# A change to a kernel

A Trainium2 kernel in Tile for eight cores. Each change is traced through the code before it is run; then its result is given, and at the end why.

## The inputs

From the reference program:

~~~python
kernel_name = 'mk_sandwich_d1_jaxref_r4_ffcc90'
~~~

The reference program's inputs, by name, type and shape, before any split over the cores:

~~~text
L0_attn_x: bfloat16 [4, 512, 512]
L0_attn_wq: bfloat16 [2048, 512]
L0_attn_wk: bfloat16 [512, 512]
L0_attn_wv: bfloat16 [512, 512]
L0_attn_wo: bfloat16 [512, 2048]
L0_attn_q_norm_w: bfloat16 [2048]
L0_attn_k_norm_w: bfloat16 [512]
L0_ffn_gate_w: bfloat16 [1408, 512]
L0_ffn_up_w: bfloat16 [1408, 512]
L0_ffn_down_w: bfloat16 [512, 1408]
L0_ffn_gate_s: bfloat16 [1408]
L0_ffn_up_s: bfloat16 [1408]
L0_ffn_down_s: bfloat16 [512]
~~~

## The kernel

This version passes the check below.

~~~python
import numpy as np
import concourse.bass as bass
import concourse.tile as tile
from concourse import mybir
from concourse.kernels.custom_comms.operand import get_peer_info
from concourse.libnrt import ArmIdentity
from concourse.masks import make_identity
BF = mybir.dt.bfloat16
F32 = mybir.dt.float32
ALU = mybir.AluOpType
ACT = mybir.ActivationFunctionType
ENG = mybir.EngineType
AX = mybir.AxisListType
GROUPS = [list(range(8))]
JS = ("core_a", "core_b")
ALL = ("core_a", "core_b", "hbm")
NH = 32
ND = 4
NV = NH - ND
def decay_tables():
    s = np.arange(128)[:, None, None]
    off = np.array([0, 128, 256])[None, :, None]
    slope = (2.0 ** (-0.25 * np.arange(ND, NH)))[None, None, :]
    return np.exp(slope * (s - off - 64.0)).astype(np.float32)
def input_shard_spec():
    return {
        "L0_attn_x": (JS, None, None),
        "L0_attn_wq": (JS, "hbm"),
        "L0_attn_wk": (JS, "hbm"),
        "L0_attn_wv": (JS, "hbm"),
        "L0_attn_wo": ("hbm", JS),
        "L0_ffn_gate_w": (ALL, None),
        "L0_ffn_up_w": (ALL, None),
        "L0_ffn_gate_s": (ALL,),
        "L0_ffn_up_s": (ALL,),
        "L0_ffn_down_w": (ALL, None),
        "L0_ffn_down_s": (ALL,),
    }
def kernel(tc, ins, outs):
    with (
        tc.sbuf_pool(name="const", bufs=1) as cp,
        tc.sbuf_pool(name="work", bufs=4) as wp,
        tc.psum_pool(name="ps", bufs=4) as pp,
        tc.manual_schedule(),
    ):
        body(tc, ins, outs, cp, wp, pp)
def body(tc, ins, outs, cp, wp, pp):
    nc = tc.nc
    out = outs[0]
    X = ins["L0_attn_x"]
    par = nc.sync.partition_id() % 2
    def bank(dtype=F32, cols=512, tag="s"):
        return pp.tile([128, cols], dtype, name="ps" + tag, tag=tag, bufs=4 if tag == "s" else 2)
    ident = cp.tile([128, 128], BF, name="ident")
    make_identity(nc, ident[:])
    ones = cp.tile([128, 128], BF, name="ones")
    nc.vector.memset(ones[:], 1.0)
    junk_in = cp.tile([128, 512], BF, name="junk_in", tag="junk")
    nc.vector.memset(junk_in[:], 0.0)
    mhalf = cp.tile([128, 4], F32, name="mhalf")
    nc.vector.memset(mhalf[:], -0.5)
    blk = cp.tile([128, 2], BF, name="blk")
    nc.vector.memset(blk[:], 0.0)
    for h in range(2):
        nc.vector.memset(blk[64 * h:64 * h + 64, h:h + 1], 1.0)
    wk_n = cp.tile([128, 256], BF, name="wk_n")
    nc.scalar.dma_start(out=wk_n[:], in_=ins["L0_attn_wk"][:, :])
    xs = cp.tile([128, 4, 512], BF, name="xs")
    nc.sync.dma_start(
        out=xs[:, 0:2, :],
        in_=X[0, bass.ds((1 - par) * 128, 256), :].rearrange("(t p) d -> p t d", p=128))
    nc.sync.dma_start(out=xs[:, 2, :], in_=X[0, bass.ds((3 - par) * 128, 128), :])
    nc.sync.dma_start(out=xs[:, 3, :], in_=X[0, bass.ds(par * 128, 128), :])
    wq_n = cp.tile([128, 4, 256], BF, name="wq_n")
    wq_v = ins["L0_attn_wq"].rearrange("(h r d) m -> h d r m", h=2, r=4)
    for h in range(2):
        nc.scalar.dma_start(out=wq_n[64 * h:64 * h + 64], in_=wq_v[h])
    wv_n = cp.tile([128, 256], BF, name="wv_n")
    nc.scalar.dma_start(out=wv_n[:], in_=ins["L0_attn_wv"][:, :])
    ftab = nc.inline_tensor(decay_tables(), name="decays")
    fac = cp.tile([128, 3, NV], F32, name="fac")
    nc.sync.dma_start(out=fac[:], in_=ftab[:, :, :])
    warm = cp.tile([128, 1], F32, name="warm")
    nc.scalar.activation(warm[:], mhalf[:, 0:1], ACT.Exp)
    qn = cp.tile([32, 2, 64], BF, name="qn")
    kn = cp.tile([8, 2, 64], BF, name="kn")
    nc.sync.dma_start(
        out=qn[:], in_=ins["L0_attn_q_norm_w"].rearrange("(h o d) -> h o d", o=1, d=64)
        .to_broadcast([32, 2, 64]))
    nc.sync.dma_start(
        out=kn[:], in_=ins["L0_attn_k_norm_w"].rearrange("(h o d) -> h o d", o=1, d=64)
        .to_broadcast([8, 2, 64]))
    table = nc.inline_tensor(
        np.stack([np.zeros((128, 1)), np.ones((128, 1))]).astype(np.float32), name="parity")
    flag = cp.tile([128, 1], F32, name="flag")
    wo_n = cp.tile([128, 2, 512], BF, name="wo_n")
    gun = [cp.tile([88, 2, 512], BF, name=f"{nm}n") for nm in ("gate", "up")]
    sbc = [cp.tile([128, 176], BF, name=f"{nm}c") for nm in ("gate", "up")]
    dn = cp.tile([64, 1408], BF, name="dn", tag="dn")
    dc = cp.tile([128, 64], BF, name="dc")
    def late_loads(after):
        first = nc.sync.dma_start(
            out=wo_n[:], in_=ins["L0_attn_wo"].rearrange("(t p) c -> p t c", p=128))
        tc.add_manual_dep(
            first.ins, after.ins.name,
            mybir.DependencyInfo(mybir.DependencyClass.Sync, mybir.DependencyReason.DATA),
            reason="loads behind the gather")
        for i, nm in enumerate(("gate", "up")):
            nc.sync.dma_start(
                out=gun[i][:], in_=ins[f"L0_ffn_{nm}_w"].rearrange("(t p) d -> p t d", t=2))
            nc.sync.dma_start(
                out=sbc[i][:],
                in_=ins[f"L0_ffn_{nm}_s"].rearrange("(o p) -> o p", o=1).to_broadcast([128, 176]))
        nc.sync.dma_start(out=dn[:], in_=ins["L0_ffn_down_w"][:, :])
        nc.sync.dma_start(
            out=dc[:], in_=ins["L0_ffn_down_s"].rearrange("(o p) -> o p", o=1).to_broadcast([128, 64]))
        nc.sync.dma_start(
            out=flag[:], in_=table[bass.ds(par, 1), :, :].rearrange("a p o -> (a p) o"))
    sk = cp.tile([128, 256], BF, name="sk")
    sq = cp.tile([128, 1024], BF, name="sq")
    sv = cp.tile([128, 256], BF, name="sv")
    so = cp.tile([128, 1024], BF, name="so")
    sgu = cp.tile([128, 8, 176], BF, name="sgu")
    sd = cp.tile([128, 704], BF, name="sd")
    gk = cp.tile([128, 8, 256], BF, name="gk", tag="gk")
    gq = cp.tile([128, 8, 1024], BF, name="gq", tag="gq")
    gv = cp.tile([128, 8, 256], BF, name="gv", tag="gv")
    go = cp.tile([128, 8, 1024], BF, name="go")
    ggu = cp.tile([128, 8, 8, 176], BF, name="ggu")
    gd = cp.tile([128, 8, 704], BF, name="gd")
    st1 = cp.tile([128, 4, 6], F32, name="st1")
    mv1 = cp.tile([128, 4, 2], F32, name="mv1")
    sm1 = cp.tile([128, 1], F32, name="sm1")
    nm1 = cp.tile([128, 4], F32, name="nm1")
    hT = cp.tile([128, 4, 512], BF, name="hT")
    rs1 = cp.tile([128, 4], F32, name="rs1")
    ev1 = cp.tile([128, 4], F32, name="ev1")
    kraw = cp.tile([128, 4, 512], BF, name="kraw", tag="D")
    kT = cp.tile([128, 4, 512], BF, name="kT")
    ksq = cp.tile([128, 4, 512], BF, name="ksq", tag="C")
    rk = cp.tile([128, 4], F32, name="rk")
    V = [cp.tile([128, 8, 65], BF, name=f"V{i}") for i in range(5)]
    for i in range(4):
        nc.gpsimd.memset(V[i][:, :, 64:65], 1.0)
    dist = cp.tile([128, 3, 128], F32, name="dist")
    nc.gpsimd.iota(dist[:], [[128, 3], [1, 128]], base=0, channel_multiplier=-1,
                   allow_small_or_imprecise_dtypes=True)
    nc.gpsimd.affine_select(out=dist[:], in_=dist[:], pattern=[[128, 3], [1, 128]], base=0,
                            channel_multiplier=-1, compare_op=ALU.is_ge, fill=1.0e6)
    nc.gpsimd.affine_select(out=dist[:], in_=dist[:], pattern=[[-128, 3], [-1, 128]], base=256,
                            channel_multiplier=1, compare_op=ALU.is_ge, fill=1.0e6)
    dec = cp.tile([128, 3, ND, 128], BF, name="dec")
    frep = cp.tile([128, 3, NV, 65], BF, name="frep", tag="frep")
    wcol = cp.tile([128, 4, 4], F32, name="wcol")
    knt = cp.tile([128, 8], F32, name="knt")
    pieces = [(gk, sk), (gq, sq), (gv, sv), (go, so), (ggu, sgu), (gd, sd)]
    with tc.collective(
        replica_groups=GROUPS, shared_outs=[g[:] for g, _ in pieces], sems=len(pieces)
    ) as cc:
        def gather(n):
            g, src = pieces[n]
            cc.remote_dma_broadcast_einops(
                g[:], src[:], remote_sem=cc.sems[n],
                repeat="R p k f -> S p k R f" if g is ggu else "R p f -> S p R f")
            cc.wait_inc(cc.sems[n], 16, acquire=[g[:]])
        def transposes(blocks, tag="s"):
            pt = bank(BF, 1024, tag=tag)
            for o, src in blocks:
                p, n = src.shape[0], src.shape[1]
                nc.tensor.transpose(pt[0:n, o:o + p], src, ident[0:p, 0:p])
            return pt
        def spread_factors(u, q):
            sl = slice(7 * q, 7 * q + 7)
            nc.gpsimd.tensor_copy(frep[:, u, sl], fac[:, u, sl].unsqueeze(2).to_broadcast([128, 7, 65]))
        pt = transposes([(128 * k, wk_n[:, 128 * k:128 * k + 128]) for k in range(2)])
        nc.vector.tensor_copy(sk[:], pt[:, 0:256])
        gather(0)
        for k in range(2):
            pt = transposes([(128 * r, wq_n[:, r, 128 * k:128 * k + 128]) for r in range(4)])
            if k == 0:
                nc.vector.tensor_copy(sq[:, 0:512], pt[:, 0:512])
            else:
                nc.scalar.copy(sq[:, 512:1024], pt[:, 0:512])
        gather(1)
        svp = transposes([(128 * k, wv_n[:, 128 * k:128 * k + 128]) for k in range(2)], tag="f")
        for q in range(4):
            spread_factors(2, q)
        hn = [wp.tile([128, 512], BF, name="hn", bufs=4) for _ in range(4)]
        def bn(i):
            nc.vector.bn_stats(st1[:, i, :], xs[:, i, :])
        def ag(i):
            nc.vector.bn_aggr(mv1[:, i, :], st1[:, i, :])
        def neg(i):
            nc.vector.tensor_scalar(nm1[:, i:i + 1], mv1[:, i, 0:1], -1.0, None, op0=ALU.mult)
        def centre(i):
            nc.scalar.activation(hn[i][:], xs[:, i, :], ACT.Identity, bias=nm1[:, i:i + 1])
        def flip(i):
            pt = transposes([(128 * k, hn[i][:, 128 * k:128 * k + 128]) for k in range(4)])
            nc.vector.tensor_copy(hT[:, :, 128 * i:128 * i + 128],
                                  pt[:, 0:512].rearrange("p (k t) -> p k t", k=4))
        junk = bank(tag="O")
        def heat(n):
            for _ in range(n):
                nc.tensor.matmul(junk[:], lhsT=ones[:], rhs=junk_in[:], start=True, stop=True)
        heat(5)
        bn(0)
        bn(1)
        ag(0)
        neg(0)
        bn(2)
        ag(1)
        neg(1)
        ag(2)
        nc.scalar.activation(hn[3][:], xs[:, 3, :], ACT.Copy, accum_out=sm1[:])
        centre(0)
        nc.vector.tensor_scalar(hn[2][:], xs[:, 2, :], mv1[:, 2, 0:1], None, op0=ALU.subtract)
        nc.vector.tensor_scalar(nm1[:, 3:4], sm1[:], 1.0 / 512, None, op0=ALU.mult)
        nc.vector.tensor_scalar(hn[3][:], xs[:, 3, :], nm1[:, 3:4], None, op0=ALU.subtract)
        centre(1)
        flip(0)
        heat(1)
        flip(2)
        flip(3)
        flip(1)
        late_loads(nc.scalar.copy(sv[:], svp[:, 0:256]))
        gather(2)
        bn(3)
        ag(3)
        nc.vector.tensor_scalar(rs1[:], mv1[:, :, 1], 1e-5, None, op0=ALU.add)
        nc.vector.tensor_scalar(ev1[:], rs1[:], 1e-6, None, op0=ALU.mult)
        for q in range(4):
            spread_factors(1, q)
        nc.gpsimd.tensor_tensor(rs1[:], rs1[:], mhalf[:], op=ALU.pow)
        for j in range(4):
            ps = bank()
            for kt in range(4):
                nc.tensor.matmul(
                    ps[:], lhsT=gk[:, 2 * j + kt // 2, 128 * (kt % 2):128 * (kt % 2) + 128],
                    rhs=hT[:, kt, :], start=kt == 0, stop=kt == 3)
            nc.scalar.activation(ksq[:, j, :], ps[:], ACT.Square)
            nc.vector.tensor_copy(kraw[:, j, :], ps[:])
        def rsqrt(dst, scale, eps):
            nc.vector.scalar_tensor_tensor(dst, dst, scale, eps, op0=ALU.mult, op1=ALU.add)
            nc.gpsimd.tensor_tensor(dst, dst, mhalf[:, 0:dst.shape[1]], op=ALU.pow)
        def k_sums():
            hk = bank(tag="O")
            for t in range(4):
                for j in range(4):
                    c = (t * 4 + j) * 2
                    nc.tensor.matmul(hk[:, c:c + 2], lhsT=ksq[:, j, 128 * t:128 * t + 128],
                                     rhs=blk[:], start=True, stop=True)
            nc.vector.reduce_sum(rk[:], hk[:, 0:32].rearrange("p (t c) -> p t c", t=4), axis=AX.X)
            rsqrt(rk[:], 1.0 / 512, ev1[:])
        pt = bank(BF, 1024, tag="O")
        nc.tensor.transpose(pt[:, 0:32], qn[:].rearrange("h i d -> h (i d)"), ident[0:32, 0:32])
        nc.tensor.transpose(pt[:, 32:40], kn[:].rearrange("h i d -> h (i d)"), ident[0:8, 0:8])
        nc.vector.tensor_scalar(knt[:], pt[:, 32:40], 0.125, None, op0=ALU.mult)
        for h in range(2):
            sl = slice(64 * h, 64 * h + 64)
            qv = pt[sl, 0:32].rearrange("p (j h r) -> p j h r", j=4, h=2)[:, :, h, :]
            kv = knt[sl].rearrange("p (j h) -> p j h", h=2)[:, :, h:h + 1].to_broadcast([64, 4, 4])
            nc.vector.tensor_tensor(wcol[sl], qv, kv, op=ALU.mult)
        qT = [[None] * 4 for _ in range(2)]
        qsq, qw, rqs, hss = [None] * 2, [None] * 2, [None] * 2, [None] * 2
        for qt in range(2):
            qsq[qt] = [cp.tile([128, 512], BF, name=f"qsq{qt}{j}", tag=f"qsq{j}") for j in range(4)]
            qw[qt] = [cp.tile([128, 512], BF, name=f"qw{qt}{j}", tag=f"qw{j}") for j in range(4)]
        qps = {}
        def q_mm(qt, j, r0, r1, tag="f"):
            if r0 == 0:
                qps[qt, j] = bank(tag=tag)
            ps = qps[qt, j]
            for r in range(r0, r1):
                for kt in range(4):
                    o = ((kt % 2) * 4 + r) * 128
                    nc.tensor.matmul(
                        ps[:, 128 * r:128 * r + 128], lhsT=gq[:, 2 * j + kt // 2, o:o + 128],
                        rhs=hT[:, kt, 256 + 128 * qt:384 + 128 * qt], start=kt == 0, stop=kt == 3)
        def q_evac(qt, j):
            ps = qps[qt, j]
            nc.scalar.activation(qsq[qt][j][:], ps[:], ACT.Square)
            nc.vector.tensor_tensor(
                qw[qt][j][:].rearrange("p (r t) -> p r t", r=4), ps[:].rearrange("p (r t) -> p r t", r=4),
                wcol[:, j, :].unsqueeze(2).to_broadcast([128, 4, 128]), op=ALU.mult)
        def q_sums(qt, tag):
            hs = bank(tag=tag)
            for j in range(4):
                for r in range(4):
                    c = (4 * j + r) * 2
                    nc.tensor.matmul(hs[:, c:c + 2], lhsT=qsq[qt][j][:, 128 * r:128 * r + 128],
                                     rhs=blk[:], start=True, stop=True)
            rq = cp.tile([128, 1], F32, name=f"rq{qt}")
            nc.vector.reduce_sum(rq[:], hs[:, 0:32], axis=AX.X)
            rsqrt(rq[:], 1.0 / 2048, ev1[:, 2 + qt:3 + qt])
            rqs[qt] = rq
        def spread(cols, nm, tag, copy):
            n = len(cols)
            dg = cp.tile([128, n, 128], BF, name=f"dg{nm}", tag=f"dg{n}")
            for t, c in enumerate(cols):
                nc.vector.tensor_scalar(dg[:, t, :], ident[:], c, None, op0=ALU.mult)
            sp = bank(tag=tag)
            nc.tensor.matmul(sp[:, 0:128 * n], lhsT=ones[:], rhs=dg[:].rearrange("p t c -> p (t c)"),
                             start=True, stop=True)
            b = cp.tile([128, n, 128], BF, name=f"sp{nm}", tag=f"sp{n}")
            copy(b[:].rearrange("p t c -> p (t c)"), sp[:, 0:128 * n])
            return b
        def q_scale(qt, tag, beside=lambda: None):
            rqb = spread([rqs[qt][:]], f"q{qt}", tag, nc.vector.tensor_copy)
            beside()
            for j in range(4):
                t = cp.tile([128, 512], BF, name=f"qT{qt}{j}")
                nc.vector.tensor_tensor(
                    t[:].rearrange("p (r t) -> p r t", r=4),
                    qw[qt][j][:].rearrange("p (r t) -> p r t", r=4),
                    rqb[:].to_broadcast([128, 4, 128]), op=ALU.mult)
                qT[qt][j] = t
        gv_v = gv[:].rearrange("p (j x) f -> p j x f", x=2)
        vps = {}
        def v_mm(i, k0, k1, tag="f"):
            if k0 == 0:
                vps[i] = bank(tag=tag)
            for kt in range(k0, k1):
                nc.tensor.matmul(
                    vps[i][:], lhsT=hT[:, kt, 128 * i:128 * i + 128],
                    rhs=gv_v[:, :, kt // 2, 128 * (kt % 2):128 * (kt % 2) + 128],
                    start=kt == 0, stop=kt == 3)
        def v_evac(i):
            nc.scalar.activation(V[i][:, :, 0:64], vps[i][:].rearrange("p (g d) -> p g d", g=8),
                                 ACT.Copy, scale=rs1[:, i:i + 1])
        vd = {}
        for slot, u in ((0, 2), (1, 1), (2, 0), (3, 0), (4, 1)):
            vd[slot] = cp.tile([128, NV, 65], BF, name=f"vd{slot}")
        def v_decay(slot, u, j):
            g0, g1 = max(2 * j, ND // 4), 2 * j + 2
            sl = slice(4 * g0 - ND, 4 * g1 - ND)
            eng = nc.gpsimd if u == 1 else nc.vector
            eng.tensor_tensor(
                vd[slot][:, sl].rearrange("p (g r) d -> p g r d", r=4),
                V[slot][:, g0:g1, :].unsqueeze(2).to_broadcast([128, g1 - g0, 4, 65]),
                frep[:, u, sl].rearrange("p (g r) d -> p g r d", r=4), op=ALU.mult)
        def send_wo(t):
            pt = transposes([(256 * r + 128 * t, wo_n[:, t, 128 * r:128 * r + 128]) for r in range(4)], tag="O")
            nc.scalar.copy(
                so[:].rearrange("p (r t f) -> p r t f", r=4, t=2)[:, :, t, :],
                pt[:, 0:1024].rearrange("p (r t f) -> p r t f", r=4, t=2)[:, :, t, :])
            if t == 1:
                gather(3)
        def send_gu(i):
                pt = transposes([(k * 176 + 88 * t, gun[i][:, t, 128 * k:128 * k + 128])
                                 for t in range(2) for k in range(4)], tag="O")
                pv = pt[:, 0:704].rearrange("p (k f) -> p k f", k=4)
                sb = sbc[i][:].unsqueeze(1).to_broadcast([128, 4, 176])
                if i == 0:
                    nc.vector.tensor_tensor(sgu[:, 0:4, :], pv, sb, op=ALU.mult)
                else:
                    nc.vector.scalar_tensor_tensor(sgu[:, 4:8, :], pv, 0.5, sb, op0=ALU.mult, op1=ALU.mult)
                    gather(4)
        def send_d():
            pt = transposes([(64 * m, dn[:, 128 * m:128 * m + 128]) for m in range(11)], tag="O")
            nc.vector.tensor_tensor(
                sd[:].rearrange("p (m f) -> p m f", m=11), pt[:, 0:704].rearrange("p (m f) -> p m f", m=11),
                dc[:].unsqueeze(1).to_broadcast([128, 11, 64]), op=ALU.mult)
            gather(5)
        def k_scale(j):
            nc.vector.tensor_tensor(kT[:, j, :], kraw[:, j, :], rkb.rearrange("p t c -> p (t c)"), op=ALU.mult)
        def decay_head(h):
            nc.scalar.activation(dec[:, 0:3, h, :], dist[:], ACT.Exp, scale=-(2.0 ** (-0.25 * h)))
        q_mm(0, 0, 0, 4)
        q_evac(0, 0)
        k_sums()
        q_mm(0, 1, 0, 4)
        q_evac(0, 1)
        decay_head(0)
        q_mm(0, 2, 0, 4, "s")
        q_evac(0, 2)
        q_mm(0, 3, 0, 4, "s")
        v_mm(0, 0, 4)
        rkb = spread([rk[:, t:t + 1] for t in range(4)], "k", "O", nc.scalar.copy)[:]
        q_evac(0, 3)
        for q in range(4):
            spread_factors(0, q)
        q_sums(0, "O")
        k_scale(0)
        v_evac(0)
        v_mm(1, 0, 4)
        decay_head(1)
        v_evac(1)
        v_mm(2, 0, 2, "s")
        q_scale(0, "O", lambda: v_mm(2, 2, 4))
        decay_head(2)
        v_evac(2)
        decay_head(3)
        UNITS = (((0, 2), (2, 0), (1, 1)), ((3, 0), (4, 1)))
        a_t = [cp.tile([128, 2048], BF, name=f"a{qt}", tag=("gk", "gv")[qt]) for qt in range(2)]
        aT = [cp.tile([128, 16, 128], BF, name=f"aT{qt}", tag=("aT", "D")[qt]) for qt in range(2)]
        pairs = [(qt, j, n) for qt in range(2) for j in range(4) for n in range(len(UNITS[qt]))]
        sps, probs = {}, {}
        def scores(k):
            qt, j, n = pairs[k]
            slot = UNITS[qt][n][0] % 4
            sps[k] = []
            for h in range(2):
                sl = slice(64 * h, 64 * h + 64)
                ps = bank()
                nc.tensor.matmul(ps[:], lhsT=kT[sl, j, 128 * slot:128 * slot + 128],
                                 rhs=qT[qt][j][sl, :], start=True, stop=True)
                sps[k].append(ps)
        def exps(k):
            qt, j, n = pairs[k]
            u = UNITS[qt][n][1]
            for h in range(2):
                g = 2 * j + h
                p = wp.tile([128, 512], BF, name="p", bufs=12)
                nc.scalar.activation(p[:], sps[k][h][:], ACT.Exp)
                if 4 * g < ND:
                    nc.vector.tensor_tensor(
                        p[:], p[:], dec[:, u, 4 * g:4 * g + 4, :].rearrange("p r t -> p (r t)"), op=ALU.mult)
                elif u in (0, 2):
                    sgn = 1 if u == 0 else -1
                    pv = p[:].rearrange("p (r t) -> p r t", r=4)
                    nc.gpsimd.affine_select(
                        out=pv, in_=pv, pattern=[[0, 4], [sgn, 128]], base=0,
                        channel_multiplier=-sgn, compare_op=ALU.is_ge, fill=0.0)
                probs[qt, j, n, h] = p
        def pv(qt, j):
            for h in range(2):
                g = 2 * j + h
                O = bank(tag="O")
                for r in range(4):
                    for n, (slot, u) in enumerate(UNITS[qt]):
                        head = 4 * g + r
                        rhs = V[slot][:, g, :] if head < ND else vd[slot][:, head - ND, :]
                        nc.tensor.matmul(
                            O[:, 65 * r:65 * r + 65], lhsT=probs[qt, j, n, h][:, 128 * r:128 * r + 128],
                            rhs=rhs, start=n == 0, stop=n == len(UNITS[qt]) - 1)
                Ov = O[:, 0:260].rearrange("p (r c) -> p r c", c=65)
                rc = wp.tile([128, 4, 1], F32, name="rc", bufs=3)
                nc.vector.reciprocal(rc[:], Ov[:, :, 64:65])
                nc.vector.tensor_tensor(
                    a_t[qt][:, 256 * g:256 * g + 256].rearrange("p (r d) -> p r d", r=4),
                    Ov[:, :, 0:64], rc[:].to_broadcast([128, 4, 64]), op=ALU.mult)
        def flip_a(qt, j):
            pt = transposes([(128 * i, a_t[qt][:, 512 * j + 128 * i:512 * j + 128 * i + 128])
                             for i in range(4)], tag="f")
            nc.vector.tensor_copy(aT[qt][:, 4 * j:4 * j + 4, :],
                                  pt[:, 0:512].rearrange("p (i t) -> p i t", i=4))
        go_v = go[:].rearrange("p s (r f) -> p s r f", r=4)
        ggu_v = ggu[:].rearrange("p k s f -> p k (s f)")
        x1 = cp.tile([128, 2, 512], F32, name="x1", tag="C")
        hd = cp.tile([128, 2, 11, 128], BF, name="hd", tag="frep")
        h2T = [cp.tile([128, 4, 128], BF, name=f"h2T{qt}") for qt in range(2)]
        ys = {}
        def norm_stats(src, nm):
            st = cp.tile([128, 6], F32, name=f"st{nm}")
            mv = cp.tile([128, 2], F32, name=f"mv{nm}")
            sc = cp.tile([128, 2], F32, name=f"sc{nm}")
            nc.vector.bn_stats(st[:], src)
            nc.vector.bn_aggr(mv[:], st[:])
            nc.vector.tensor_scalar(sc[:, 1:2], mv[:, 1:2], 1e-5, None, op0=ALU.add)
            nc.gpsimd.tensor_tensor(sc[:, 1:2], sc[:, 1:2], mhalf[:, 0:1], op=ALU.pow)
            return mv, sc
        def centred(src, mv, sc):
            nc.vector.tensor_scalar(sc[:, 0:1], mv[:, 0:1], -1.0, None, op0=ALU.mult)
            t = wp.tile([128, 512], F32, name="t", bufs=2)
            nc.scalar.activation(t[:], src, ACT.Identity, bias=sc[:, 0:1])
            return t
        def scaled_add(dst, t, sc, add):
            nc.vector.scalar_tensor_tensor(dst, t[:], sc[:, 1:2], add, op0=ALU.mult, op1=ALU.add)
        def proj_mm(qt, i0, i1, tag):
            if i0 == 0:
                ys[qt] = bank(tag=tag)
            for i in range(i0, i1):
                nc.tensor.matmul(ys[qt][:], lhsT=aT[qt][:, i, :],
                                 rhs=go_v[:, 2 * (i // 4):2 * (i // 4) + 2, i % 4, :],
                                 start=i == 0, stop=i == 15)
        norm, h2s, dgs = {}, {}, {}
        def proj_stats(qt):
            norm[qt] = norm_stats(ys[qt][:], f"2{qt}")
        def proj_centre(qt):
            norm[qt] = centred(ys[qt][:], *norm[qt]), norm[qt][1]
        def proj_add(qt):
            h2s[qt] = cp.tile([128, 512], BF, name=f"h2{qt}")
            scaled_add(h2s[qt][:], *norm[qt], hn[2 + qt][:])
            norm[qt] = norm_stats(h2s[qt][:], f"3{qt}")
        def proj_diag(qt):
            dgs[qt] = cp.tile([128, 128], BF, name=f"dh{qt}")
            nc.vector.tensor_scalar(dgs[qt][:], ident[:], norm[qt][1][:, 1:2], None, op0=ALU.mult)
        def proj_flip(qt):
            pt = bank()
            for k in range(4):
                nc.tensor.matmul(pt[:, 128 * k:128 * k + 128], lhsT=h2s[qt][:, 128 * k:128 * k + 128],
                                 rhs=dgs[qt][:], start=True, stop=True)
            nc.scalar.copy(h2T[qt][:], pt[:].rearrange("p (k t) -> p k t", k=4))
        def residual(qt):
            nc.scalar.activation(x1[:, qt, :], h2s[qt][:], ACT.Identity, bias=mv1[:, 2 + qt, 0:1])
        gps = {}
        def gate_up_mm(qt, m0, tag="s"):
            n = min(2, 11 - m0)
            ps = gps[qt, m0] = bank(tag=tag)
            for gu in range(2):
                for e in range(n):
                    for k in range(4):
                        o = (2 * gu + e) * 128
                        nc.tensor.matmul(
                            ps[:, o:o + 128],
                            lhsT=ggu_v[:, 4 * gu + k, 128 * (m0 + e):128 * (m0 + e) + 128],
                            rhs=h2T[qt][:, k, :], start=k == 0, stop=k == 3)
        def gate_up_act(qt, m0):
            n = min(2, 11 - m0)
            ps = gps[qt, m0]
            th = wp.tile([128, 256], F32, name="th", bufs=3)
            c = 128 * n
            nc.scalar.activation(th[:, 0:c], ps[:, 0:c], ACT.Tanh, scale=0.5)
            nc.vector.scalar_tensor_tensor(th[:, 0:c], th[:, 0:c], 1.0, ps[:, 0:c],
                                           op0=ALU.add, op1=ALU.mult)
            nc.vector.tensor_tensor(
                hd[:, qt, m0:m0 + n, :].rearrange("p m t -> p (m t)"), th[:, 0:c],
                ps[:, 256:256 + c], op=ALU.mult)
        def gate_up(qt, m0):
            gate_up_mm(qt, m0)
            gate_up_act(qt, m0)
        def down_mm(qt, m0=0, m1=11):
            if m0 == 0:
                ys[qt] = bank(tag="O")
            for m in range(m0, m1):
                nc.tensor.matmul(ys[qt][:], lhsT=hd[:, qt, m, :],
                                 rhs=gd[:, :, 64 * m:64 * m + 64], start=m == 0, stop=m == 10)
        def final_norm(qt):
            mv, sc = norm_stats(ys[qt][:], f"4{qt}")
            t = centred(ys[qt][:], mv, sc)
            scaled_add(gq[:, 0, 512 * qt:512 * qt + 512], t, sc, x1[:, qt, :])
        def v_flag():
            nc.vector.tensor_scalar(V[4][:], V[0][:], flag[:], None, op0=ALU.mult)
        def decays(qt, j):
            return [lambda slot=slot, u=u: v_decay(slot, u, j) for slot, u in UNITS[qt]]
        Q1 = lambda j, h: (lambda: q_mm(1, j, 2 * h, 2 * h + 2))
        vd1 = lambda qt, j, n: (lambda: v_decay(*UNITS[qt][n], j))
        call = lambda f, *a: (lambda: f(*a))
        fill = {
            0: [vd1(0, 0, 2), vd1(0, 0, 0), call(k_scale, 1), vd1(0, 0, 1), Q1(0, 0), Q1(0, 1), call(q_evac, 1, 0)],
            1: [vd1(0, 1, 2), Q1(1, 0), call(send_wo, 0), Q1(1, 1), call(q_evac, 1, 1), vd1(0, 1, 0)],
            2: [call(send_wo, 1), call(k_scale, 2), Q1(2, 0), vd1(0, 1, 1)],
            3: [Q1(2, 1), call(q_evac, 1, 2), vd1(0, 2, 2)],
            4: [call(send_gu, 0), Q1(3, 0), vd1(0, 2, 0)],
            5: [call(send_gu, 1), Q1(3, 1), call(q_evac, 1, 3), call(k_scale, 3)],
            6: [vd1(0, 2, 1), call(v_mm, 3, 0, 2), vd1(0, 3, 2)],
            7: [call(v_mm, 3, 2, 4), call(v_evac, 3), call(q_sums, 1, "f"), vd1(0, 3, 0)],
            8: [vd1(0, 3, 1)],
            9: [v_flag, call(q_scale, 1, "f")],
            10: [vd1(1, 0, 1), vd1(1, 0, 0)],
            11: [call(send_d), vd1(1, 1, 1)],
            12: [vd1(1, 1, 0), call(proj_mm, 0, 0, 4, "f")],
            13: [vd1(1, 2, 1), call(proj_mm, 0, 4, 8, "f")],
            14: [vd1(1, 2, 0), call(proj_mm, 0, 8, 12, "f")],
            15: [vd1(1, 3, 1), call(proj_mm, 0, 12, 16, "f"), call(proj_stats, 0)],
            16: [call(proj_centre, 0), call(proj_add, 0)],
            17: [vd1(1, 3, 0), call(proj_diag, 0)],
            18: [call(proj_flip, 0), call(gate_up_mm, 0, 0), call(gate_up_act, 0, 0)],
            19: [call(gate_up_mm, 0, 2), call(gate_up_act, 0, 2)],
        }
        scores(0)
        done = []
        for k, (qt, j, n) in enumerate(pairs):
            if k + 1 < len(pairs):
                scores(k + 1)
            exps(k)
            for f in fill.get(k, ()):
                f()
            if k > 0 and n == 0:
                pv(*pairs[k - 1][:2])
                done.append(pairs[k - 1][:2])
            elif n == len(UNITS[qt]) - 1 and done:
                flip_a(*done[-1])
        gate_up(0, 4)
        pv(1, 3)
        gate_up(0, 6)
        flip_a(1, 3)
        proj_mm(1, 0, 12, "f")
        gate_up_mm(0, 8)
        proj_mm(1, 12, 16, "f")
        proj_stats(1)
        gate_up_act(0, 8)
        proj_centre(1)
        gate_up_mm(0, 10)
        proj_add(1)
        gate_up_act(0, 10)
        down_mm(0)
        proj_diag(1)
        proj_flip(1)
        residual(0)
        residual(1)
        gate_up(1, 0)
        gate_up(1, 2)
        final_norm(0)
    where = {}
    for n in range(128):
        arm = ArmIdentity(n, n=128)
        where[arm.logical] = arm.pa
    with tc.collective(replica_groups=GROUPS, shared_outs=[gq[:]], sems=2) as cc:
        def finish(qt):
            cols = slice(512 * qt, 512 * qt + 512)
            for arm in tc.SwitchCoreId([ENG.Pool], n=128):
                r = arm.logical % 8
                if r == 0:
                    if qt == 0:
                        cc.wait_entry_barrier(synchronizes=[gq[:]])
                    engines = sum(
                        bin(get_peer_info(where[arm.logical + q], arm.pa).peer_dma_mask).count("1")
                        for q in range(1, 8))
                    cc.wait_inc(cc.sems[qt], engines, acquire=[gq[:, 1:8, cols]])
                else:
                    peer = get_peer_info(arm.pa, where[arm.logical - r])
                    cc.remote_dma(
                        gq[:, r, cols], gq[:, 0, cols], remote_sem=cc.sems[qt], pid=peer.peer_pid,
                        routing_id=peer.peer_routing_id, dma_engine_mask=peer.peer_dma_mask)
            src = gq[:].rearrange("p (j x) f -> p j x f", x=2)
            for x in range(2):
                row = (3 - x) * 128 if qt == 0 else x * 128
                eng = nc.sync if x == 0 or qt == 0 else nc.scalar
                eng.dma_start(out=out[:, row:row + 128, :].rearrange("j p f -> p j f"),
                              in_=src[:, :, x, cols])
        finish(0)
        for m0 in (4, 6, 8, 10):
            gate_up(1, m0)
        down_mm(1)
        final_norm(1)
        finish(1)
~~~

## The check

Each version is built for the chip and then run in the instruction-level simulator with its race detector on. The run must end, and the outputs must be finite and agree with the reference within bounds. A version can fail by a data race, a semaphore race, a deadlock, NaN or inf, wrong values, a read of memory that it has not written, or a refusal by the build. The simulator fills memory that was never written with NaN and refuses most reads of bytes that still belong to an earlier tile. Tile gives a tile its slot at its first write; tiles of one tag take their slots in the order in which the code first writes them, while other ready work may be reordered; a deadlock over slots is found when the kernel is built. The race detector takes semaphore waits and drains, with what follows from them, as order. Queue order serves between TensorE's matmuls and transposes, except in the row-tile case below; on another engine it does not order a compute instruction's write after an earlier compute instruction's read, whatever the distance. It also counts as data races, when nothing orders them, two engines on one PSUM bank and 32-partition quadrant, reads included; two matmuls from different row tiles of one tiling mode into one bank and quadrant; and two Pool instructions in which different Q7 cores both read or both write the same 16 partitions, the cores being counted from each operand's start partition. A wait on an engine's compute instruction covers its earlier compute instructions. Most reads of SBUF or PSUM bytes last written under another tensor's name are refused, padding included.

## Change 1, to the kernel above

~~~diff
--- before.py
+++ after.py
@@ -105,6 +105,8 @@
             first.ins, after.ins.name,
             mybir.DependencyInfo(mybir.DependencyClass.Sync, mybir.DependencyReason.DATA),
             reason="loads behind the gather")
+        nc.sync.dma_start(
+            out=flag[:], in_=table[bass.ds(par, 1), :, :].rearrange("a p o -> (a p) o"))
         for i, nm in enumerate(("gate", "up")):
             nc.sync.dma_start(
                 out=gun[i][:], in_=ins[f"L0_ffn_{nm}_w"].rearrange("(t p) d -> p t d", t=2))
@@ -114,8 +116,6 @@
         nc.sync.dma_start(out=dn[:], in_=ins["L0_ffn_down_w"][:, :])
         nc.sync.dma_start(
             out=dc[:], in_=ins["L0_ffn_down_s"].rearrange("(o p) -> o p", o=1).to_broadcast([128, 64]))
-        nc.sync.dma_start(
-            out=flag[:], in_=table[bass.ds(par, 1), :, :].rearrange("a p o -> (a p) o"))
     sk = cp.tile([128, 256], BF, name="sk")
     sq = cp.tile([128, 1024], BF, name="sq")
     sv = cp.tile([128, 256], BF, name="sv")
@@ -184,7 +184,7 @@
         gather(1)
         svp = transposes([(128 * k, wv_n[:, 128 * k:128 * k + 128]) for k in range(2)], tag="f")
         for q in range(4):
-            spread_factors(2, q)
+            spread_factors(0, q)
         hn = [wp.tile([128, 512], BF, name="hn", bufs=4) for _ in range(4)]
         def bn(i):
             nc.vector.bn_stats(st1[:, i, :], xs[:, i, :])
@@ -365,35 +365,39 @@
             nc.vector.tensor_tensor(kT[:, j, :], kraw[:, j, :], rkb.rearrange("p t c -> p (t c)"), op=ALU.mult)
         def decay_head(h):
             nc.scalar.activation(dec[:, 0:3, h, :], dist[:], ACT.Exp, scale=-(2.0 ** (-0.25 * h)))
-        q_mm(0, 0, 0, 4)
-        q_evac(0, 0)
+        def decay_head(h):
+            nc.scalar.activation(dec[:, 0:3, h, :], dist[:], ACT.Exp, scale=-(2.0 ** (-0.25 * h)))
+        def v_flag():
+            nc.vector.tensor_scalar(V[4][:], V[0][:], flag[:], None, op0=ALU.mult)
+        q_mm(1, 0, 0, 4)
+        q_evac(1, 0)
         k_sums()
-        q_mm(0, 1, 0, 4)
-        q_evac(0, 1)
+        q_mm(1, 1, 0, 4)
+        q_evac(1, 1)
         decay_head(0)
-        q_mm(0, 2, 0, 4, "s")
-        q_evac(0, 2)
-        q_mm(0, 3, 0, 4, "s")
+        q_mm(1, 2, 0, 4, "s")
+        q_evac(1, 2)
+        q_mm(1, 3, 0, 4, "s")
+        v_mm(3, 0, 4)
+        rkb = spread([rk[:, t:t + 1] for t in range(4)], "k", "O", nc.scalar.copy)[:]
+        q_evac(1, 3)
+        for q in range(4):
+            spread_factors(2, q)
         v_mm(0, 0, 4)
-        rkb = spread([rk[:, t:t + 1] for t in range(4)], "k", "O", nc.scalar.copy)[:]
-        q_evac(0, 3)
-        for q in range(4):
-            spread_factors(0, q)
-        q_sums(0, "O")
+        q_sums(1, "O")
         k_scale(0)
+        v_evac(3)
+        decay_head(1)
         v_evac(0)
-        v_mm(1, 0, 4)
-        decay_head(1)
-        v_evac(1)
-        v_mm(2, 0, 2, "s")
-        q_scale(0, "O", lambda: v_mm(2, 2, 4))
+        send_wo(0)
+        q_scale(1, "O", lambda: send_wo(1))
         decay_head(2)
-        v_evac(2)
+        v_flag()
         decay_head(3)
         UNITS = (((0, 2), (2, 0), (1, 1)), ((3, 0), (4, 1)))
         a_t = [cp.tile([128, 2048], BF, name=f"a{qt}", tag=("gk", "gv")[qt]) for qt in range(2)]
         aT = [cp.tile([128, 16, 128], BF, name=f"aT{qt}", tag=("aT", "D")[qt]) for qt in range(2)]
-        pairs = [(qt, j, n) for qt in range(2) for j in range(4) for n in range(len(UNITS[qt]))]
+        pairs = [(qt, j, n) for qt in (1, 0) for j in range(4) for n in range(len(UNITS[qt]))]
         sps, probs = {}, {}
         def scores(k):
             qt, j, n = pairs[k]
@@ -516,8 +520,8 @@
             nc.vector.tensor_tensor(
                 hd[:, qt, m0:m0 + n, :].rearrange("p m t -> p (m t)"), th[:, 0:c],
                 ps[:, 256:256 + c], op=ALU.mult)
-        def gate_up(qt, m0):
-            gate_up_mm(qt, m0)
+        def gate_up(qt, m0, tag="s"):
+            gate_up_mm(qt, m0, tag)
             gate_up_act(qt, m0)
         def down_mm(qt, m0=0, m1=11):
             if m0 == 0:
@@ -529,69 +533,59 @@
             mv, sc = norm_stats(ys[qt][:], f"4{qt}")
             t = centred(ys[qt][:], mv, sc)
             scaled_add(gq[:, 0, 512 * qt:512 * qt + 512], t, sc, x1[:, qt, :])
-        def v_flag():
-            nc.vector.tensor_scalar(V[4][:], V[0][:], flag[:], None, op0=ALU.mult)
-        def decays(qt, j):
-            return [lambda slot=slot, u=u: v_decay(slot, u, j) for slot, u in UNITS[qt]]
-        Q1 = lambda j, h: (lambda: q_mm(1, j, 2 * h, 2 * h + 2))
         vd1 = lambda qt, j, n: (lambda: v_decay(*UNITS[qt][n], j))
         call = lambda f, *a: (lambda: f(*a))
         fill = {
-            0: [vd1(0, 0, 2), vd1(0, 0, 0), call(k_scale, 1), vd1(0, 0, 1), Q1(0, 0), Q1(0, 1), call(q_evac, 1, 0)],
-            1: [vd1(0, 1, 2), Q1(1, 0), call(send_wo, 0), Q1(1, 1), call(q_evac, 1, 1), vd1(0, 1, 0)],
-            2: [call(send_wo, 1), call(k_scale, 2), Q1(2, 0), vd1(0, 1, 1)],
-            3: [Q1(2, 1), call(q_evac, 1, 2), vd1(0, 2, 2)],
-            4: [call(send_gu, 0), Q1(3, 0), vd1(0, 2, 0)],
-            5: [call(send_gu, 1), Q1(3, 1), call(q_evac, 1, 3), call(k_scale, 3)],
-            6: [vd1(0, 2, 1), call(v_mm, 3, 0, 2), vd1(0, 3, 2)],
-            7: [call(v_mm, 3, 2, 4), call(v_evac, 3), call(q_sums, 1, "f"), vd1(0, 3, 0)],
-            8: [vd1(0, 3, 1)],
-            9: [v_flag, call(q_scale, 1, "f")],
-            10: [vd1(1, 0, 1), vd1(1, 0, 0)],
-            11: [call(send_d), vd1(1, 1, 1)],
-            12: [vd1(1, 1, 0), call(proj_mm, 0, 0, 4, "f")],
-            13: [vd1(1, 2, 1), call(proj_mm, 0, 4, 8, "f")],
-            14: [vd1(1, 2, 0), call(proj_mm, 0, 8, 12, "f")],
-            15: [vd1(1, 3, 1), call(proj_mm, 0, 12, 16, "f"), call(proj_stats, 0)],
-            16: [call(proj_centre, 0), call(proj_add, 0)],
-            17: [vd1(1, 3, 0), call(proj_diag, 0)],
-            18: [call(proj_flip, 0), call(gate_up_mm, 0, 0), call(gate_up_act, 0, 0)],
-            19: [call(gate_up_mm, 0, 2), call(gate_up_act, 0, 2)],
+            0: [vd1(1, 0, 0), vd1(1, 0, 1), call(q_mm, 0, 0, 0, 4), call(q_evac, 0, 0), call(k_scale, 1)],
+            1: [vd1(1, 1, 1), call(q_mm, 0, 1, 0, 4), call(q_evac, 0, 1), vd1(1, 1, 0)],
+            2: [call(q_mm, 0, 2, 0, 4), call(pv, 1, 0), call(q_evac, 0, 2)],
+            3: [vd1(1, 2, 1), call(k_scale, 2), call(q_mm, 0, 3, 0, 4), call(q_evac, 0, 3), call(flip_a, 1, 0),
+                vd1(1, 2, 0)],
+            4: [call(v_mm, 1, 0, 4), call(v_evac, 1), call(pv, 1, 1), call(q_sums, 0, "f")],
+            5: [vd1(1, 3, 1), call(k_scale, 3), call(v_mm, 2, 0, 4), call(v_evac, 2), call(flip_a, 1, 1),
+                vd1(1, 3, 0)],
+            6: [call(q_scale, 0, "f"), call(pv, 1, 2), call(send_gu, 0)],
+            7: [vd1(0, 0, 2), call(flip_a, 1, 2), call(send_gu, 1)],
+            8: [vd1(0, 0, 0), vd1(0, 0, 1), call(pv, 1, 3), call(proj_mm, 1, 0, 4, "f")],
+            9: [vd1(0, 1, 2), call(proj_mm, 1, 4, 8, "f"), call(flip_a, 1, 3), call(send_d)],
+            10: [vd1(0, 1, 0), call(proj_mm, 1, 8, 12, "f")],
+            11: [call(pv, 0, 0), call(proj_mm, 1, 12, 16, "f"), vd1(0, 1, 1), call(proj_stats, 1)],
+            12: [vd1(0, 2, 2), call(proj_centre, 1)],
+            13: [call(flip_a, 0, 0), call(proj_add, 1)],
+            14: [vd1(0, 2, 0), call(pv, 0, 1), vd1(0, 2, 1), call(proj_diag, 1)],
+            15: [call(proj_flip, 1), vd1(0, 3, 2), vd1(0, 3, 0)],
+            16: [call(gate_up, 1, 0, "f"), call(flip_a, 0, 1)],
+            17: [call(pv, 0, 2), vd1(0, 3, 1), call(gate_up, 1, 2, "f")],
+            18: [call(gate_up, 1, 4, "f"), call(flip_a, 0, 2)],
+            19: [call(gate_up, 1, 6, "f")],
         }
         scores(0)
-        done = []
-        for k, (qt, j, n) in enumerate(pairs):
+        for k in range(len(pairs)):
             if k + 1 < len(pairs):
                 scores(k + 1)
             exps(k)
-            for f in fill.get(k, ()):
+            for f in fill[k]:
                 f()
-            if k > 0 and n == 0:
-                pv(*pairs[k - 1][:2])
-                done.append(pairs[k - 1][:2])
-            elif n == len(UNITS[qt]) - 1 and done:
-                flip_a(*done[-1])
-        gate_up(0, 4)
-        pv(1, 3)
-        gate_up(0, 6)
-        flip_a(1, 3)
-        proj_mm(1, 0, 12, "f")
-        gate_up_mm(0, 8)
-        proj_mm(1, 12, 16, "f")
-        proj_stats(1)
-        gate_up_act(0, 8)
-        proj_centre(1)
-        gate_up_mm(0, 10)
-        proj_add(1)
-        gate_up_act(0, 10)
-        down_mm(0)
-        proj_diag(1)
-        proj_flip(1)
+        pv(0, 3)
+        proj_mm(0, 0, 8, "f")
+        flip_a(0, 3)
+        proj_mm(0, 8, 12, "f")
+        gate_up_mm(1, 8)
+        proj_mm(0, 12, 16, "f")
+        proj_stats(0)
+        gate_up_act(1, 8)
+        proj_centre(0)
+        gate_up_mm(1, 10)
+        proj_add(0)
+        gate_up_act(1, 10)
+        down_mm(1)
+        proj_diag(0)
+        proj_flip(0)
+        residual(1)
         residual(0)
-        residual(1)
-        gate_up(1, 0)
-        gate_up(1, 2)
-        final_norm(0)
+        gate_up(0, 0)
+        gate_up(0, 2)
+        final_norm(1)
     where = {}
     for n in range(128):
         arm = ArmIdentity(n, n=128)
@@ -602,7 +596,7 @@
             for arm in tc.SwitchCoreId([ENG.Pool], n=128):
                 r = arm.logical % 8
                 if r == 0:
-                    if qt == 0:
+                    if qt == 1:
                         cc.wait_entry_barrier(synchronizes=[gq[:]])
                     engines = sum(
                         bin(get_peer_info(where[arm.logical + q], arm.pa).peer_dma_mask).count("1")
@@ -616,12 +610,12 @@
             src = gq[:].rearrange("p (j x) f -> p j x f", x=2)
             for x in range(2):
                 row = (3 - x) * 128 if qt == 0 else x * 128
-                eng = nc.sync if x == 0 or qt == 0 else nc.scalar
+                eng = nc.sync if x == 0 or qt == 1 else nc.scalar
                 eng.dma_start(out=out[:, row:row + 128, :].rearrange("j p f -> p j f"),
                               in_=src[:, :, x, cols])
+        finish(1)
+        for m0 in (4, 6, 8, 10):
+            gate_up(0, m0)
+        down_mm(0)
+        final_norm(0)
         finish(0)
-        for m0 in (4, 6, 8, 10):
-            gate_up(1, m0)
-        down_mm(1)
-        final_norm(1)
-        finish(1)
~~~

### Trace

1. The hunks, in order.
   - `late_loads`: the `flag` DMA moves ahead of the gate/up loads, on the same sync queue.
   - First `spread_factors` block: u=2 becomes u=0 (Pool writes `frep[:, 0]`).
   - Prologue: query tile 1 goes first (`q_mm`, `q_evac`, `q_sums`, `q_scale`). `v_mm(3)` and `v_mm(0)` stay early, while `v_mm(1)` and `v_mm(2)` leave for the loop. `send_wo` and `v_flag` move in, `decay_head` is defined twice, and `pairs` runs qt over (1, 0).
   - `gate_up` gains a tag argument.
   - `fill` is rewritten. `pv` and `flip_a` become explicit fill entries. The tags involved include s, f, O, gv, D, frep, qsq and qw.
   - Tail: the qt roles swap, including `wait_entry_barrier` and the output queues.

2. `flag` and the small moves. `v_flag` reads `flag[:]` and `V[0]`. The `flag` DMA is traced in `late_loads`, and `v_evac(0)` and the `V[0]` ones memset come earlier in the code. `V[4][:]` is written whole, ones column included through `V[0]`. The second `decay_head` is identical to the first. `frep` gets u=0 early, u=1 in the middle and u=2 in the prologue, so all three exist before the first `v_decay`. These close.

3. Tags `qsq{j}` and `qw{j}` hold one slot each, shared by qt 0 and qt 1. Does the reversed order block? The first writes are `q_evac(1, j)` in the prologue, then `q_evac(0, j)` in fills 0 to 3. The last readers of the qt=1 tiles are `q_sums(1, "O")` and `q_scale(1, "O", ...)`, both before the loop. The slots free in time. `dg1` and `sp1` behave the same way. This closes.

4. New loop, key rows. `UNITS[1]` has two units, so pairs 0..7 are (1, j, n) with j = k // 2, and pairs 8..19 are qt=0 with three units each. Trip k runs `scores(k + 1)`, then `exps(k)`, then `fill[k]`. `scores(8)` in trip 7 reads `qT[0][0]`, made by `q_scale(0, "f")` in fill 6, so that closes.

5. `kT` against `scores`. `scores(2)` in trip 1 reads `kT[:, 1]`, which `k_scale(1)` wrote in fill 0. `scores(4)` is pair (1, 2, 0). It is issued at the head of trip 3 and reads `kT[sl, 2, ...]`. Who wrote those bytes? `k_scale(2)` is in fill 3, later in that same trip. Likewise `scores(6)` heads trip 5, and `k_scale(3)` is in fill 5. So `kT[:, 2]` and `kT[:, 3]` are read in code order before any write of them, and the later write becomes a write after read. That would be a read of never-written SBUF, if the kernel builds.

6. Tag "gv". `a_t` is made with `tag=("gk", "gv")[qt]`, unchanged, so `a_t[1]` takes the single slot of `gv`. Its first write is in `pv(1, 0)`: `nc.vector.tensor_tensor(a_t[qt][:, 256 * g:...` in fill 2. `gv` is read by `v_mm` through `rhs=gv_v[...]`. Its last reads are now `call(v_mm, 1, 0, 4)` in fill 4 and `call(v_mm, 2, 0, 4)` in fill 5. Does the slot come free before fill 2 needs it? In code order, no. The `a_t[1]` write must wait for the release of `gv`, which waits for `v_mm(2)`.

7. Could that wait be met by moving `v_mm(1)` and `v_mm(2)` earlier? Each takes a new "f" PSUM tile by `vps[i] = bank(tag=tag)`, and tiles of one tag are first written in code order. The "f" tiles from fill 2 are `q_mm(0, 2)` (fill 2), `q_mm(0, 3)` and the `pt` of `flip_a(1, 0)` (fill 3), then `v_mm(1)` (fill 4), then the `q_sums(0)` tile, then `v_mm(2)` (fill 5). `flip_a(1, 0)` fills its `pt` by transposing `a_t[1][:, 0:512]`, so its first write needs `pv(1, 0)` done.
   The chain is: `a_t[1]` write → release of `gv` → `v_mm(1)` → "f" order → `flip_a(1, 0)` transpose → `a_t[1]` write. It is a closed cycle. Reordering other ready work does not open it, because every edge is data, slot or tag order.

8. Was the cycle absent before? There, `v_mm(3, 2, 4)` in fill 7 was the last read of `gv`, and `pv(1, 0)` came at trip 14, when n is 0 and the previous pair is (1, 0, 1). The slot was free then. The reversal of qt created the cycle.

9. Tag "D". `aT[1]` shares the slot of `kraw`. Its first write is the `nc.vector.tensor_copy(aT[qt][...` of `flip_a(1, 0)` in fill 3. `kraw` is still read by `k_scale(3)` in fill 5, on VectorE too. In code order this is a second blocked slot. `k_scale(3)` needs only `kraw` and `rkb` as data, but `tc.manual_schedule()` keeps it behind that copy on VectorE, and `scores(6)` already reads its destination `kT[:, 3]` earlier. This one is as absolute as step 7.

10. Tag "frep". `hd` shares the slot of `frep`. Its first write is in `gate_up(1, 0, "f")` in fill 16. `frep` is read by `vd1(0, 3, 1)` in fill 17, which is `v_decay(2, 0, 3)` with u=0, on VectorE. In VectorE code order the `hd` write precedes that read. This is a third slot taken before its last reader. The old code had its last decay in fill 17 and `hd` in fill 18.

11. The rest. `proj_mm(1, 12, 16)` in fill 11 follows `flip_a(1, 3)` in fill 9. `proj_mm(0, 8, 12)` follows `flip_a(0, 2)` in fill 18, and `proj_mm(0, 12, 16)` follows `flip_a(0, 3)`. During fills 8 to 11 `proj_mm(1)` keeps one "f" bank, and the flip takes the other. `x1` on tag "C" is first written at `residual(1)`, long after `k_sums` read `ksq`. `finish(1)` carries the entry barrier through `if qt == 1` and comes first. These close.

12. Weighing. The cycle of steps 6 and 7 is certain under any order that keeps the tag order, and slot deadlocks are found when the kernel is built. The unwritten `kT` reads of step 5 are real, but they would show only once a built kernel runs. Steps 9 and 10 point the same way as step 7. The forecast is a deadlock at the build, centred on `a_t[1]` waiting for `gv`.

Verdict before the run: it deadlocks (chance of passing: 2 in 100).

### Result

The version deadlocked.

~~~text
concourse.bass_interp.DeadlockException: Deadlock detected!
Tile a1_524 (needed by I-635, InstTensorTensor from kernel.py::443) is waiting for a slot of tag 'gv' of pool 'const' (bufs=1); all of that tag's slots are held by gv_157.
If the tiles on a line above must be live at the same time, raise bufs= for their tag or give some of them another tag.
Core 0, ins I-646, InstReciprocal from kernel.py::442 deadlocked waiting for instruction I-635, InstTensorTensor from kernel.py::443 to start in instruction I-646
Core 0, ins I-647, InstTensorTensor from kernel.py::443 deadlocked waiting for instruction I-646, InstReciprocal from kernel.py::442 to complete in instruction I-647
Core 0, ins I-649, InstTensorTensor from kernel.py::282 deadlocked waiting for instruction I-647, InstTensorTensor from kernel.py::443 to start in instruction I-649
Core 0, ins I-659, InstTensorTensor from kernel.py::365 deadlocked waiting for instruction I-649, InstTensorTensor from kernel.py::282 to start in instruction I-659
Core 0, ins I-678, InstTensorTensor from kernel.py::282 deadlocked waiting for instruction I-659, InstTensorTensor from kernel.py::365 to start in instruction I-678
Core 0, ins I-680, InstMatmult from kernel.py::170 deadlocked waiting for instruction I-635, InstTensorTensor from kernel.py::443 to complete in instruction I-680
Core 0, ins I-681, InstMatmult from kernel.py::170 deadlocked waiting for instruction I-635, InstTensorTensor from kernel.py::443 to complete in instruction I-681
Core 0, ins I-681, InstMatmult from kernel.py::170 deadlocked waiting for instruction I-680, InstMatmult from kernel.py::170 to start in instruction I-681
Core 0, ins I-682, InstMatmult from kernel.py::170 deadlocked waiting for instruct
~~~

## Trying a fix

Step 7 found this cycle: `a1_524`, first written by `I-635` (kernel.py::443), awaits tag `gv`, held by `gv_157`; the transposes `I-680` and `I-681` await `I-635`. The message is cut. The patch puts both late V projections before `pv(1, 0)`; steps 5, 9 and 10 need mending too.

~~~diff
--- before.py
+++ after.py
@@ -539,10 +539,11 @@
             0: [vd1(1, 0, 0), vd1(1, 0, 1), call(q_mm, 0, 0, 0, 4), call(q_evac, 0, 0), call(k_scale, 1)],
             1: [vd1(1, 1, 1), call(q_mm, 0, 1, 0, 4), call(q_evac, 0, 1), vd1(1, 1, 0)],
-            2: [call(q_mm, 0, 2, 0, 4), call(pv, 1, 0), call(q_evac, 0, 2)],
-            3: [vd1(1, 2, 1), call(k_scale, 2), call(q_mm, 0, 3, 0, 4), call(q_evac, 0, 3), call(flip_a, 1, 0),
+            2: [call(k_scale, 2), call(k_scale, 3), call(v_mm, 1, 0, 4), call(v_evac, 1),
+                call(v_mm, 2, 0, 4), call(v_evac, 2),
+                call(q_mm, 0, 2, 0, 4), call(pv, 1, 0), call(q_evac, 0, 2)],
+            3: [vd1(1, 2, 1), call(q_mm, 0, 3, 0, 4), call(q_evac, 0, 3), call(flip_a, 1, 0),
                 vd1(1, 2, 0)],
-            4: [call(v_mm, 1, 0, 4), call(v_evac, 1), call(pv, 1, 1), call(q_sums, 0, "f")],
-            5: [vd1(1, 3, 1), call(k_scale, 3), call(v_mm, 2, 0, 4), call(v_evac, 2), call(flip_a, 1, 1),
-                vd1(1, 3, 0)],
+            4: [call(pv, 1, 1), call(q_sums, 0, "f")],
+            5: [vd1(1, 3, 1), call(flip_a, 1, 1), vd1(1, 3, 0)],
             6: [call(q_scale, 0, "f"), call(pv, 1, 2), call(send_gu, 0)],
             7: [vd1(0, 0, 2), call(flip_a, 1, 2), call(send_gu, 1)],
@@ -553,8 +554,8 @@
             12: [vd1(0, 2, 2), call(proj_centre, 1)],
             13: [call(flip_a, 0, 0), call(proj_add, 1)],
-            14: [vd1(0, 2, 0), call(pv, 0, 1), vd1(0, 2, 1), call(proj_diag, 1)],
-            15: [call(proj_flip, 1), vd1(0, 3, 2), vd1(0, 3, 0)],
+            14: [vd1(0, 2, 0), call(pv, 0, 1), vd1(0, 2, 1), vd1(0, 3, 0), vd1(0, 3, 1), call(proj_diag, 1)],
+            15: [call(proj_flip, 1), vd1(0, 3, 2)],
             16: [call(gate_up, 1, 0, "f"), call(flip_a, 0, 1)],
-            17: [call(pv, 0, 2), vd1(0, 3, 1), call(gate_up, 1, 2, "f")],
+            17: [call(pv, 0, 2), call(gate_up, 1, 2, "f")],
             18: [call(gate_up, 1, 4, "f"), call(flip_a, 0, 2)],
             19: [call(gate_up, 1, 6, "f")],
~~~

All reads of `gv` and `kraw` now precede the first writes of `a_t[1]` and `aT[1]`, `kT` columns 2 and 3 precede their scores, and every `frep` read precedes `hd`. The moved projections each free their "f" bank at once, so two banks suffice, and no space is added. Live `p` tiles stay at or below eight of twelve. A race or ordering fault hidden by the deadlock remains possible, but the new order leaves no visible one. Chance of passing: 84 in 100.

The patched version passed the check.

The run confirms the patched order as a whole; it was not run on a chip. The patch cures the fault for the check. It gives up the spread of the V projections and K scales over fills 3 to 5, and no run isolates the moves for steps 5, 9 and 10. "must precede" is too strong: `gk`, last read before the loop, could serve `a_t[1]` in place of `gv`. `vd1(0, 3, 0)` had no need to move.

## Why change 1 failed

A tile takes its slot at its first write, and tiles of one tag are first written in code order; both rules stand with the check. A borrowed slot therefore needs the old tensor's last read to be free of any wait on the new tile, through other tags too.

Before the change `pv(1, 0)` ran in trip 14, and the last `v_mm`, that of tile 3, stood in fill 7, so `gv` was free when `a_t[1]` asked for it.

On a chip. The build stops while the instructions are being ordered, so no program exists and nothing reaches a chip.

The trace in hindsight. The forecast was right. Steps 6 and 7 decided it and hold; the last edge, through "f" to `v_mm(1)`, is read from the code, since the message is cut off before it.

Step 1 is false in one point: `v_mm(3)` does not "stay early", since it stood in fills 6 and 7 before and the change moves it into the prologue. The forecast does not turn on it.

The failing build leaves steps 5, 9 and 10 unproved. The patched version removes the order that each describes: `k_scale(2)` and `k_scale(3)` stand in fill 2, ahead of `scores(4)`, `scores(6)` and `flip_a(1, 0)`, and the last reads of `frep` stand in fill 15, ahead of `gate_up(1, 0, "f")`. Its pass does not show that any of the three would have failed alone.

To carry over. When a change reverses the order of two halves whose tiles borrow single slots from earlier tensors, list for each borrowed tag the new first write and the old tensor's last read, and check whether that read waits for the write, be it by data, by engine order or through another tag.
